# A change to a kernel

A Trainium2 kernel in raw Bass. Each change is traced through the code before it is run; then its result is given, and at the end why.

## The inputs

From the reference program:

~~~python
kernel_name = 'mk_pixart_seq_d2_seqx_r4_7b0447'
~~~

The reference program's inputs, by name, type and shape:

~~~text
x: float32 [8, 112, 256]
ctx_1024: float32 [8, 375, 256]
cond_1024: float32 [8, 256]
L0_xcond_Wq: float32 [256, 256]
L0_xcond_bq: float32 [256]
L0_xcond_Wkv: float32 [256, 512]
L0_xcond_bkv: float32 [512]
L0_xcond_Wp: float32 [256, 256]
L0_xcond_bp: float32 [256]
L0_xcond_Wss_q: float32 [256, 512]
L0_xcond_bss_q: float32 [512]
L0_xcond_Wss_kv: float32 [256, 512]
L0_xcond_bss_kv: float32 [512]
L1_xcond_ada_w: float32 [256, 1536]
L1_xcond_ada_b: float32 [1536]
L1_xcond_qkv_w: float32 [256, 768]
L1_xcond_qkv_b: float32 [768]
L1_xcond_self_o_w: float32 [256, 256]
L1_xcond_self_o_b: float32 [256]
L1_xcond_norm2_g: float32 [256]
L1_xcond_norm2_b: float32 [256]
L1_xcond_q_w: float32 [256, 256]
L1_xcond_q_b: float32 [256]
L1_xcond_kv_w: float32 [256, 512]
L1_xcond_kv_b: float32 [512]
L1_xcond_cross_o_w: float32 [256, 256]
L1_xcond_cross_o_b: float32 [256]
L1_xcond_mlp_w1: float32 [256, 1024]
L1_xcond_mlp_b1: float32 [1024]
L1_xcond_mlp_w2: float32 [1024, 256]
L1_xcond_mlp_b2: float32 [256]
~~~

## The kernel

This version passes the check below. Parts that the changes do not touch are left out, as marked.

~~~python
from contextlib import ExitStack
import numpy as np
import concourse.bass as bass
from concourse import mybir
F32 = mybir.dt.float32
BF16 = mybir.dt.bfloat16
ALU = mybir.AluOpType
ACT = mybir.ActivationFunctionType
AX_X = mybir.AxisListType.X
P = 128
B, T, L, C = 8, 112, 375, 256
H, D = 16, 16
CH = C // P
HC = P // D
# ... lines 15 to 21 left out
NTERM = len(TERMS_K)
WIDE = B * T + P - T
QUAD = 4
DEEP = NTERM * D
AUG = DEEP + 3
MODS = [("q_scale", 1.0), ("q_bias", 0.0), ("kv_scale", 1.0), ("kv_bias", 0.0),
        ("shift_msa", 0.0), ("scale_msa", 1.0), ("shift_mlp", 0.0), ("scale_mlp", 1.0)]
def wait(eng, sem, count):
    if isinstance(count, int) and count <= 0:
        return
    eng.wait_ge(sem, count)
def wait_all(eng, pairs):
    for sem, count in pairs:
        eng.wait_ge(sem, count)
class Parts:
    def __init__(self, tensor, vector, scalar, gpsimd, sync, **more):
        self.tensor, self.vector, self.scalar, self.gpsimd, self.sync = tensor, vector, scalar, gpsimd, sync
        self.more = more
class Room:
    def __init__(self, space):
        self.space, self.at = space, 0
    def take(self, shape, dt=F32):
        words = int(np.prod(shape[1:])) * (2 if dt == BF16 else 4) // 4
        view = self.space[0:shape[0], self.at:self.at + words]
        self.at += words
        if dt == BF16:
            view = view.bitcast(BF16)
        names = "abcd"[:len(shape) - 1]
        if len(names) == 1:
            return view
        return view.rearrange(f"p ({' '.join(names)}) -> p {' '.join(names)}", **dict(zip(names[1:], shape[2:])))
# ... lines 53 to 65 left out
def allocate(nc, ctx, dram):
    sh = Shared()
    def sb(name, shape, dt=F32):
        return ctx.enter_context(nc.sbuf_tensor(name, shape, dt))
    sh.dram = dram
    sh.bank = [ctx.enter_context(nc.psum_tensor(f"bank{i}", [P, 512], F32)) for i in range(8)]
    sh.ident = sb("ident", [P, P])
    sh.ident_bf = sb("ident_bf", [P, P], BF16)
    sh.x = sb("x_tokens", [T, B, C])
    sh.ctx = sb("ctx_tokens", [P, B, NT, C])
    sh.ctx_mean = sb("ctx_mean", [P, B, NT])
    sh.ctx_rstd = sb("ctx_rstd", [P, B, NT])
    sh.silu_t = sb("silu_t", [P, CH, B])
    sh.mod = sb("mod", [P, len(MODS), CH, B])
    gates = [sb(f"gate{g}", [P, B * C]) for g in range(2)]
    sh.gate_space = gates
    sh.gate = [g[0:T, :].rearrange("t (b c) -> t b c", c=C) for g in gates]
    sh.wq0 = sb("wq0", [P, CH, C])
    sh.wkv0 = sb("wkv0", [P, CH, 2 * C])
    sh.wo0 = sb("wo0", [P, CH, C])
    sh.wqkv1 = sb("wqkv1", [P, CH, 3 * C])
    sh.wo1 = sb("wo1", [P, CH, C])
    sh.wq2 = sb("wq2", [P, CH, C])
    sh.wkv2 = sb("wkv2", [P, CH, 2 * C])
    sh.wo2 = sb("wo2", [P, CH, C])
    sh.bcol = sb("bias_columns", [P, 9, CH])
    sh.bhid = sb("bias_hidden", [P, HID // P])
    sh.brow = sb("bias_rows", [P, 7, C])
    sh.q_all = sb("q_stack_all", [AUG, H, WIDE], BF16)
    k_space = sb("k_stack_all", [P, H, WIDE], BF16)
    sh.k_all = k_space[0:AUG]
    mod_w = k_space[:, :, :].rearrange("p h n -> p (h n)").bitcast(F32)
    sh.wss = mod_w[:, 0:CH * 4 * C].rearrange("p (k n) -> p k n", k=CH)
    sh.ctx_t = [mod_w[:, i * CH * L:(i + 1) * CH * L].rearrange("p (c n) -> p c n", c=CH) for i in range(4)]
    at = 4 * CH * L
    sh.w1 = mod_w[:, at:at + CH * HID].rearrange("p (k n) -> p k n", k=CH)
    sh.w2 = mod_w[:, at + CH * HID:at + 2 * CH * HID].rearrange("p (k n) -> p k n", n=C)
    sh.wada = mod_w[:, at:at + CH * 6 * C].rearrange("p (k n) -> p k n", k=CH)
    sh.v_space = sb("v_all", [P, B * H * (D + 1)])
    sh.v_all = sh.v_space[0:T, :].rearrange("t (b h e) -> t b h e", b=B, h=H)
    sh.k_space = sb("k_stack", [P, 2 * H * NT * P // 2])
    stack = Room(sh.k_space)
    sh.k_st = [stack.take([AUG, H, NT * P], BF16) for i in range(2)]
    sh.v_sb = [sb(f"v_tokens{i}", [P, NT, H, D + 1]) for i in range(2)]
# ... lines 110 to 112 left out
def load(nc, sh, ctx, sems, ins):
    def sb(name, shape, dt=F32):
        return ctx.enter_context(nc.sbuf_tensor(name, shape, dt))
# ... lines 116 to 122 left out
        sems.new(n) for n in ("cond_in", "ctx_zero", "zeroed", "ident_set", "half_set"))
    exp_done, silu_step, silu_ready, silu_t_psum, silu_t_ready, mod_psum = (
        sems.new(n) for n in ("exp_done", "silu_step", "silu_ready", "silu_t_psum", "silu_t_ready", "mod_psum"))
    stats_done, aggr_done, veps_done = (sems.new(n) for n in ("stats_done", "aggr_done", "veps_done"))
    sh.mod_in = sems.new("mod_in")
    sh.x_in = sems.new("x_in")
    sh.wq_in = sems.new("wq_in")
    sh.ctx_in = sems.new("ctx_in")
    sh.w_in = sems.new("w_in")
    sh.late_in = sems.new("late_in")
    sh.mod_done = sems.new("mod_done")
    sh.ctx_stats_done = sems.new("ctx_stats_done")
    sh.consts_done = sems.new("consts_done")
# ... lines 136 to 187 left out
    def scalar(act):
        act.wait_ge(cond_in, 16)
        act.activation(e[:, :], cond[:, :], ACT.Exp, scale=-1.0).then_inc(exp_done, 1)
    def vector(dve):
        dve.memset(sh.ctx[96:P, :, NT - 1, :], 0.0).then_inc(ctx_zero, 1)
        dve.wait_ge(exp_done, 1)
        dve.tensor_scalar(den[:, :], e[:, :], 1.0, None, ALU.add).then_inc(silu_step, 1)
        dve.wait_ge(silu_step, 1)
        dve.reciprocal(sig[:, :], den[:, :]).then_inc(silu_step, 1)
        dve.wait_ge(silu_step, 2)
        dve.tensor_tensor(silu[:, :], cond[:, :], sig[:, :], ALU.mult).then_inc(silu_ready, 1)
        dve.wait_ge(silu_t_psum, 1)
        dve.tensor_copy(sh.silu_t[:, :, :], sh.bank[6][:, 0:CH * B].rearrange("p (k b) -> p k b", b=B)).then_inc(silu_t_ready, 1)
# ... lines 201 to 219 left out
    def tensor(pe):
        pe.wait_ge(silu_ready, 1)
        pe.wait_ge(ident_set, 2)
        for k in range(CH):
            last = pe.transpose(sh.bank[6][:, k * B:(k + 1) * B], silu[:, k * P:(k + 1) * P], sh.ident[0:B, 0:B])
# ... lines 225 to 227 left out
        for m in range(4):
            for k in range(CH):
                o = (m * CH + k) * B
                for kk in range(CH):
                    last = pe.matmul(sh.bank[7][:, o:o + B], sh.wss[:, kk, m * C + k * P:m * C + (k + 1) * P],
                                     sh.silu_t[:, kk, :], start=kk == 0, stop=kk == CH - 1)
        last.then_inc(mod_psum, 1)
    return Parts(tensor, vector, scalar, gpsimd, sync, gpsimd_late=gpsimd_late, vector_mod=vector_mod, vector_late=vector_late)
def modulate_second(nc, sh, ctx, sems, ins):
    def sb(name, shape, dt=F32):
        return ctx.enter_context(nc.sbuf_tensor(name, shape, dt))
# ... lines 239 to 242 left out
        sems.new(n) for n in ("ada_bias_in", "ada_mod_psum", "gate_psum", "gates_ready", "gate_dram"))
    sh.gate_in = sems.new("gate_in")
    sh.mod1_done = sems.new("mod1_done")
# ... lines 246 to 259 left out
    def vector(dve):
        dve.wait_ge(bias_in, 16 * 6)
        dve.wait_ge(mod_psum, 1)
        mp = sh.bank[6][:, 0:4 * CH * B].rearrange("p (m k b) -> p m k b", k=CH, b=B)
        for m in range(4):
            for k in range(CH):
                dve.tensor_scalar(sh.mod[:, 4 + m, k, :], mp[:, m, k, :], bmod[:, m, k:k + 1], MODS[4 + m][1], ALU.add, ALU.add).then_inc(sh.mod1_done, 1)
        dve.wait_ge(gate_psum, 1)
        for g in range(2):
            dve.tensor_tensor(gates[:, g, :], sh.bank[7][0:B, g * C:(g + 1) * C], bgate[:, g, :], ALU.add).then_inc(gates_ready, 1)
    def tensor(pe):
        for m in range(4):
            for k in range(CH):
                o = (m * CH + k) * B
                for kk in range(CH):
                    last = pe.matmul(sh.bank[6][:, o:o + B], sh.wada[:, kk, part_at[m] + k * P:part_at[m] + (k + 1) * P],
                                     sh.silu_t[:, kk, :], start=kk == 0, stop=kk == CH - 1)
        last.then_inc(mod_psum, 1)
        for g in range(2):
            for kk in range(CH):
                last = pe.matmul(sh.bank[7][0:B, g * C:(g + 1) * C], sh.silu_t[:, kk, :],
                                 sh.wada[:, kk, gate_at[g]:gate_at[g] + C], start=kk == 0, stop=kk == CH - 1)
        last.then_inc(gate_psum, 1)
    return Parts(tensor, vector, None, None, sync, gate_psum=gate_psum, gates_ready=gates_ready)
def project(nc, sh, ctx, sems, name, eps, scale_of, bias_of, wq, bq, qkv, rooms, tensor_first=(), scalar_first=(), k_first=(), v_first=()):
    N4 = QUAD * T
    QUADS = B // QUAD
    def sb(n, shape, dt=F32):
        return ctx.enter_context(nc.sbuf_tensor(f"{name}_{n}", shape, dt))
    def sem(n):
        return sems.new(f"{name}_{n}")
# ... lines 291 to 304 left out
        sem(n) for n in ("half_set", "qb_set", "stats_done", "aggr_done", "veps_done", "rstd_done", "xn_done"))
    xt_psum, xt_done, proj_psum, v_psum, full_done, v_done, split = (
        sem(n) for n in ("xt_psum", "xt_done", "proj_psum", "v_psum", "full_done", "v_done", "split"))
    written = sem("written")
    stacked = [sem(f"stacked{i}") for i in range(QUADS)]
# ... lines 310 to 313 left out
    def vector_norm(dve, first=()):
# ... lines 315 to 329 left out
    def vector(dve):
        for i in range(QUADS):
            for n, k in enumerate(kinds):
                at = NK * i + n
                dve.wait_ge(full_done, CH * (at + 1))
                wait(dve, written, 16 * (at - NK + 1))
                dve.tensor_copy(part[k][:, 0, :, :], full[k][:, :, :]).then_inc(split, 1)
                dve.wait_ge(split, 4 * at + 1)
                dve.tensor_tensor(rest[:, :, :], full[k][:, :, :], part[k][:, 0, :, :], ALU.subtract).then_inc(split, 1)
                dve.wait_ge(split, 4 * at + 2)
                dve.tensor_copy(part[k][:, 1, :, :], rest[:, :, :]).then_inc(split, 1)
                dve.wait_ge(split, 4 * at + 3)
                dve.tensor_tensor(part[k][:, 2, :, :], rest[:, :, :], part[k][:, 1, :, :], ALU.subtract).then_inc(split, 1)
            if qkv:
                for j in range(0, QUAD, 2):
                    n = 2 * i + j // 2
                    dve.wait_ge(v_psum, n + 1)
                    b = QUAD * i + j
                    dve.tensor_tensor(sh.v_all[:, b:b + 2, :, 0:D],
                                      sh.bank[6 + j // 2][0:T, :].rearrange("t (j h d) -> t j h d", j=2, d=D),
                                      sh.brow[0:T, 2:3, :].rearrange("t o (h d) -> t o h d", d=D).broadcast_to([T, 2, H, D]),
                                      ALU.add).then_inc(v_done, 1)
# ... lines 352 to 356 left out
    def scalar(act):
        act.wait_ge(qb_set, 1)
        wait_all(act, scalar_first)
        for i in range(QUADS):
            for c in range(CH):
                act.wait_ge(xt_psum, CH * i + c + 1)
                for j in range(QUAD):
                    b = QUAD * i + j
                    act.activation(xt[i][:, c, j * T:(j + 1) * T], sh.bank[c][:, j * T:(j + 1) * T], ACT.Identity,
                                   bias=bias_of(c, b), scale=scale_of(c, b)).then_inc(xt_done, 1)
            for n, k in enumerate(kinds):
                at = NK * i + n
                wait(act, split, 4 * (at - NK + 1))
                for m in range(CH):
                    act.wait_ge(proj_psum, CH * at + m + 1)
                    act.activation(full[k][:, m, :], banks_of[k][m][:, 0:N4], ACT.Identity,
                                   bias=bias_col[k][:, m:m + 1], scale=SCALE if k == "q" else 1.0).then_inc(full_done, 1)
    def tensor(pe):
        for i in range(QUADS):
            pe.wait_ge(xn_done, QUAD * (i + 1))
            wait(pe, xt_done, CH * QUAD * i)
            for c in range(CH):
                for j in range(QUAD):
                    last = pe.transpose(sh.bank[c][:, j * T:(j + 1) * T], xn[:, QUAD * i + j, c * P:(c + 1) * P], sh.ident[0:T, 0:T])
                last.then_inc(xt_psum, 1)
# ... lines 382 to 384 left out
            for n, k in enumerate(kinds):
                for m in range(CH):
                    wait(pe, full_done, CH * (NK * (i - 1) + n) + m + 1)
                    for c in range(CH):
                        last = pe.matmul(banks_of[k][m][:, 0:N4], wq[:, c, n * C + m * P:n * C + (m + 1) * P], xt[i][:, c, :],
                                         start=c == 0, stop=c == CH - 1)
                    last.then_inc(proj_psum, 1)
            if qkv:
                if i == 0:
                    wait_all(pe, v_first)
                for j in range(0, QUAD, 2):
                    wait(pe, v_done, 2 * (i - 1) + j // 2 + 1)
                    for jj in (j, j + 1):
                        for c in range(CH):
                            last = pe.matmul(sh.bank[6 + j // 2][0:T, (jj - j) * C:(jj - j + 1) * C], xt[i][:, c, jj * T:(jj + 1) * T],
                                             wq[:, c, 2 * C:3 * C], start=c == 0, stop=c == CH - 1)
                    last.then_inc(v_psum, 1)
    def sync(sp):
        for i in range(QUADS):
            for n, k in enumerate(kinds):
                at = NK * i + n
                sp.wait_ge(split, 4 * (at + 1))
                d = sh.dram[f"{k}_parts"]
                sp.dma_start(d[i].rearrange("t c p n -> p t c n"), part[k][:, :, :, :]).then_inc(written, 16)
                sp.wait_ge(written, 16 * (at + 1))
                if k == "k" and i == 0:
                    wait_all(sp, k_first)
                for s, w in enumerate(terms[k]):
                    sp.dma_start(all_of[k][s * D:(s + 1) * D, :, i * N4:(i + 1) * N4],
                                 d[i, w].rearrange("c (h d) n -> d (c h) n", d=D)).then_inc(stacked[i], 16)
    return Parts(tensor, vector, scalar, gpsimd, sync, vector_norm=vector_norm,
# ... lines 416 to 422 stand in the diff
    GH = 4
    NG = H // GH
    NU = NG * nt
# ... lines 426 to 443 stand in the diff
    pv_sb = sb("pv_sb", [P, NG * T])
    rden = sb("rden", [T, H])
    on = sb("on", [T, C])
    ot = sb("ot", [P, CH, T])
    if gate is not None:
        gated, bog = sb("gated", [T, C]), sb("bog", [T, C])
# ... lines 450 to 456 stand in the diff
    stacked = [[sem(f"stacked{s}{c}") for c in range(CH)] for s in range(2)]
    v_done, w_copied, w_ordered = sem("v_done"), sem("w_copied"), sem("w_ordered")
    v_loaded = [sem(f"v_loaded{s}") for s in range(2)]
    s_psum, max_done, nm_step, nm_psum, nm_done = (sem(n) for n in ("s_psum", "max_done", "nm_step", "nm_psum", "nm_done"))
# ... lines 461 to 468 stand in the diff
    def fill_no(slot, k):
        if isinstance(slot, int):
            return sum(has_fill(s, j) for s in range(-3, slot) for j in range(6)) + sum(has_fill(slot, j) for j in range(k))
        return 6 * slot + 12 + k
    def pe_fill(pe, slot, k, par):
        wait(pe, fill_read, fill_no(slot, k))
        if k in (K0, K1):
            m = k - K0
            for c in range(CH):
                ins_ = pe.matmul(cx[:, 0:L], wkv[:, c, m * P:(m + 1) * P], ct[par][:, c, :], start=c == 0, stop=c == CH - 1)
        elif k in (V0, V1):
            for t in ((0, 1) if k == V0 else (2,)):
                rows = keys[t]
                for c in range(CH):
                    ins_ = pe.matmul(cx[0:rows, (t % 2) * C:(t % 2 + 1) * C], ct[1 - par][:, c, t * P:t * P + rows], wkv[:, c, C:2 * C],
                                     start=c == 0, stop=c == CH - 1)
        else:
            c = k - T0
            if c == 0:
                wait(pe, xn_done, NT * (slot + 4))
            for t, rows in enumerate(keys):
                ins_ = pe.transpose(cx[:, t * P:t * P + rows], xn[0:rows, t, c * P:(c + 1) * P], sh.ident[0:rows, 0:rows])
# ... lines 491 to 498 stand in the diff
                pe.wait_ge(stacked[par][1], cnt * 16 * NTERM)
            wait(pe, max_done, NS * b + (i - 2 if i else 0))
            for h in range(i * HS, (i + 1) * HS):
                o = (h - i * HS) * T
                w = L if cross else T
                keys_h = sh.k_st[par][0:DEEP, h, 0:w] if cross else sh.k_all[0:DEEP, h, bass.ds(b * T, T)]
                ins_ = pe.matmul(score[i % 3][:, o:o + w], sh.q_all[0:DEEP, h, bass.ds(b * T, P)], keys_h, start=True, stop=True)
# ... lines 506 to 512 stand in the diff
        if u == 0:
            pe.wait_ge(nm_in[par], 16 * cnt)
        wait(pe, exp_done, NU * b + u - 1)
        for j in range(GH):
            h = g * GH + j
            keys_h = sh.k_st[par][0:AUG, h, t * P:(t + 1) * P] if cross else sh.k_all[0:AUG, h, bass.ds(b * T, P)]
            ins_ = pe.matmul(score_t[u % 2][:, j * T:(j + 1) * T], keys_h, sh.q_all[0:AUG, h, bass.ds(b * T, T)],
                             start=True, stop=True)
        ins_.then_inc(st_psum, 1)
    def pe_values(pe, b, slot, par, u, cnt):
        g, t = u // nt, u % nt
        if u == 0:
            wait(pe, pv_read, b)
            if cross:
                pe.wait_ge(v_done, NT * (b + 1))
            else:
                pe.wait_ge(v_loaded[par], 16 * cnt)
        pe.wait_ge(exp_done, NU * b + u + 1)
        rows = keys[t]
        for j in range(GH):
            h = g * GH + j
# ... lines 534 to 545 stand in the diff
        elif step == 1:
            pe.wait_ge(on_done, b + 1)
            for c in range(CH):
                ins_ = pe.transpose(tb[:, c * T:(c + 1) * T], on[:, c * P:(c + 1) * P], sh.ident[0:T, 0:T])
            ins_.then_inc(tail2, 1)
        else:
            pe.wait_ge(ot_done, b + 1)
# ... lines 553 to 564 stand in the diff
                pe_scores(pe, b + LAG, (par + LAG) % 2, S_AT[u], S_AT[u + 1], cnt[1])
                if u == MAX_AT:
                    pe_max_t(pe, b + LAG)
            if has_e and u > 0:
                pe_values(pe, b, b, par, u - 1, cnt[0])
    def act_slot(act, b, par, cnt, has_e, has_s, has_tail):
        for u in range(NU + 1):
            if has_e and u < NU:
                rows = keys[u % nt]
                act.wait_ge(st_psum, NU * b + u + 1)
                wait(act, pv_psum, NU * b + u - 1)
                act.activation(prob[u % 2][0:rows, :], score_t[u % 2][0:rows, 0:GH * T], ACT.Exp).then_inc(exp_done, 1)
            if has_s and cross and u == LOAD_MAX_AT:
                load_max(act, b + LAG, (par + LAG) % 2)
            if has_tail and TAIL_AT.get(u) == 1:
                act.wait_ge(tail2, b)
                act.activation(ot[:, :, :], tb[:, 0:CH * T].rearrange("p (c n) -> p c n", c=CH), ACT.Copy).then_inc(ot_done, 1)
            if FILL_AT.get(u) in (K0, K1) and has_fill(b, K0):
                m = FILL_AT[u] - K0
                act.wait_ge(fill_psum, fill_no(b, K0 + m) + 1)
                act.activation(kf[:, m, :], cx[:, 0:L], ACT.Identity, bias=bk[:, m:m + 1])
                wait(act, stacked[par][m], 16 * NTERM * cnt[0])
                act.activation(kp[par][:, 0, m, :], cx[:, 0:L], ACT.Identity, bias=bk[:, m:m + 1]).then_inc(fill_read, 1)
            if cross and u in MID_AT and has_fill(b, K0):
                m = MID_AT[u]
                act.wait_ge(rest_done, CH * (b + 2) + m + 1)
                act.activation(kp[par][:, 1, m, :], kr[:, m, :], ACT.Copy).then_inc(mid_done, 1)
            if FILL_AT.get(u) in (V0, V1) and has_fill(b, V0):
                k = FILL_AT[u]
                act.wait_ge(fill_psum, fill_no(b, k) + 1)
                wait(act, pv_psum, NU * b)
                for t in ((0, 1) if k == V0 else (2,)):
                    rows = keys[t]
                    last = act.activation(sh.v_sb[1 - par][0:rows, t, :, 0:D],
                                          cx[0:rows, (t % 2) * C:(t % 2 + 1) * C].rearrange("p (h d) -> p h d", d=D), ACT.Copy)
                last.then_inc(fill_read, 1)
            if FILL_AT.get(u) in (T0, T1) and has_fill(b, T0):
                c = FILL_AT[u] - T0
                act.wait_ge(fill_psum, fill_no(b, T0 + c) + 1)
                if ln:
                    act.activation(ct[1 - par][:, c, :], cx[:, 0:L], ACT.Identity, bias=sh.mod[:, 3, c, bass.ds(b + 3, 1)],
                                   scale=sh.mod[:, 2, c, bass.ds(b + 3, 1)]).then_inc(fill_read, 1)
                else:
                    act.activation(ct[1 - par][:, c, :], cx[:, 0:L], ACT.Copy).then_inc(fill_read, 1)
        if has_e:
            act.wait_ge(pv_psum, NU * b + NU)
            wait(act, tail1, b)
            act.activation(pv_sb[:, :], pv[:, 0:NG * T], ACT.Copy).then_inc(pv_read, 1)
    def dve_norm_context(dve, b):
        if not isinstance(b, int) or b > 0:
            dve.wait_ge(fill_psum, fill_no(b - 4, T1) + 1)
        for t in range(NT):
            x_in = sh.ctx[:, bass.ds(b, 1), t, :]
            if ln:
# ... lines 619 to 622 left out
    def dve_slot(dve, b, par, cnt, has_e, has_s, has_tail, norm_next):
        for u in range(NU + 1):
            if has_tail and TAIL_AT.get(u) == 0:
                dve.wait_ge(tail1, b)
                tp = tb[0:T, :].rearrange("t (h e) -> t h e", e=32)
                dve.reciprocal(rden[:, :], tp[:, :, D]).then_inc(rden_done, 1)
                dve.wait_ge(rden_done, b)
                dve.tensor_tensor(on[:, :].rearrange("t (h d) -> t h d", d=D), tp[:, :, 0:D],
                                  rden[:, :].rearrange("t (h o) -> t h o", o=1).broadcast_to([T, H, D]), ALU.mult).then_inc(on_done, 1)
            if has_tail and TAIL_AT.get(u) == 2:
                xb = sh.x[:, bass.ds(b - 1, 1), :].rearrange("t o c -> t (o c)")
# ... lines 634 to 645 stand in the diff
                    dve.wait_ge(s_psum, NS * n + i + 1)
                    if i == 0:
                        wait(dve, nm_step, 4 * n)
                    w = L if cross else T
                    dve.tensor_reduce(nmax[:, i * HS:(i + 1) * HS], score[i % 3][0:T, 0:HS * w].rearrange("t (h k) -> t h k", k=w),
                                      AX_X, ALU.max, negate=True).then_inc(max_done, 1)
            if has_s and u == MAX_AT:
                dve.wait_ge(max_done, NS * (n + 1))
                wait(dve, nm_psum, n)
                dve.tensor_copy(nparts[:, 0, :], nmax[:, :]).then_inc(nm_step, 1)
                dve.wait_ge(nm_step, 4 * n + 1)
                dve.tensor_tensor(nrest[:, :], nmax[:, :], nparts[:, 0, :], ALU.subtract).then_inc(nm_step, 1)
                dve.wait_ge(nm_step, 4 * n + 2)
                dve.tensor_copy(nparts[:, 1, :], nrest[:, :]).then_inc(nm_step, 1)
                dve.wait_ge(nm_step, 4 * n + 3)
# ... lines 661 to 667 stand in the diff
        if has_e:
            xb = sh.x[:, bass.ds(b, 1), :].rearrange("t o c -> t (o c)")
            if gate is None:
                pool.tensor_tensor(xb, xb, sh.brow[0:T, bo_row, :], ALU.add).then_inc(base_done, 1)
            else:
                wait(pool, base_done, b)
                pool.tensor_tensor(bog[:, :], sh.gate[gate][:, bass.ds(b, 1), :].rearrange("t o c -> t (o c)"),
                                   sh.brow[0:T, bo_row, :], ALU.mult).then_inc(bog_done, 1)
                pool.wait_ge(bog_done, b + 1)
                pool.tensor_tensor(xb, xb, bog[:, :], ALU.add).then_inc(base_done, 1)
        if cross and has_fill(b, K0):
            for m in range(CH):
                n = CH * (b + 2) + m
                pool.wait_ge(fill_read, fill_no(b, K0 + m) + 1)
                pool.tensor_tensor(kr[:, m, :], kf[:, m, :], kp[par][:, 0, m, :], ALU.subtract).then_inc(rest_done, 1)
                pool.wait_ge(mid_done, n + 1)
                pool.tensor_tensor(kp[par][:, 2, m, :], kr[:, m, :], kp[par][:, 1, m, :], ALU.subtract).then_inc(split[m], 3)
        if cross and has_fill(b, V0):
            for t, k in enumerate((V0, V0, V1)):
                if t != 1:
                    pool.wait_ge(fill_read, fill_no(b, k) + 1)
                v = sh.v_sb[1 - par][0:keys[t], t, :, 0:D]
                pool.tensor_tensor(v, v, sh.brow[0:keys[t], bv_row, :].rearrange("p (h d) -> p h d", d=D), ALU.add).then_inc(v_done, 1)
    def sp_load_half(sp, b, par, c):
        wait(sp, st_psum, NU * (b - 2) + (NU // 2) * (c + 1))
        sp.wait_ge(split[c], 3 * (b + 1))
        for s, w in enumerate(TERMS_K):
            sp.dma_start(sh.k_st[par][s * D:(s + 1) * D, c * HC:(c + 1) * HC, 0:L], kp[par][:, w, c, :]).then_inc(stacked[par][c], 16)
    def load_max(eng, b, par):
        eng.wait_ge(nm_done, b + 1)
        eng.dma_start(sh.q_all[DEEP:AUG, :, bass.ds(b * T, T)], nm_t[par][:, :]).then_inc(nm_in[par], 16)
    def sp_load_values(sp, b, par):
        wait(sp, pv_psum, NU * (b - 1))
        sp.dma_start(sh.v_sb[par][0:T, 0, :, :], sh.v_all[:, bass.ds(b, 1), :, :]).then_inc(v_loaded[par], 16)
    def sp_slot(sp, b, par, cnt, has_s, has_load):
        if has_load and cross:
            sp_load_half(sp, b + 2, par, 0)
        elif has_load:
            sp_load_values(sp, b + 2, par)
        if has_s and not cross:
# ... lines 708 to 759 stand in the diff
    with ExitStack() as ctx:
        semaphores = ctx.enter_context(Semaphores(nc))
        def sb(n, shape, dt=F32):
            return ctx.enter_context(nc.sbuf_tensor(f"mlp_{n}", shape, dt))
        def sem(n):
            return semaphores.new(f"mlp_{n}")
        w1, w2 = sh.w1, sh.w2
        stats, mv, veps, half, rstd, pause = sb("stats", [T, 2, 6]), sb("mv", [T, 2, 2]), sb("veps", [T, 2]), sb("half", [T, 2]), sb("rstd", [T, 2]), sb("pause", [T, 1])
        xn = sb("xn", [T, 2, C])
# ... lines 769 to 771 left out
        half_set, stats_done, aggr_done, veps_done, rstd_done, xn_done = (
            sem(n) for n in ("half_set", "stats_done", "aggr_done", "veps_done", "rstd_done", "xn_done"))
        xt_psum, xt_done, h_psum, hid_done, y_psum, y_step, stored = (
            sem(n) for n in ("xt_psum", "xt_done", "h_psum", "hid_done", "y_psum", "y_step", "stored"))
        xt_bank, y_bank = sh.bank[0], sh.bank[7]
        def norm(dve, p):
# ... lines 778 to 784 left out
            dve.tensor_scalar(veps[:, :], mv[:, :, 1], 1e-6, None, ALU.add).then_inc(veps_done, 1)
            dve.wait_ge(rstd_done, p + 1)
            wait(dve, xt_psum, p)
# ... lines 788 to 790 left out
        def modulate(dve, p):
            dve.wait_ge(xt_psum, p + 1)
            for c in range(CH):
                for j in range(2):
                    o = (c * 2 + j) * T
                    dve.tensor_scalar(xt[:, c, j * T:(j + 1) * T], xt_bank[:, o:o + T], sh.mod[:, 7, c, bass.ds(2 * p + j, 1)],
                                      sh.mod[:, 6, c, bass.ds(2 * p + j, 1)], ALU.mult, ALU.add).then_inc(xt_done, 1)
        def finish(dve, p):
            dve.wait_ge(y_psum, p + 1)
            dve.tensor_tensor(y[:, :, :], y_bank[0:T, :].rearrange("t (j c) -> t j c", j=2),
                              sh.brow[0:T, 6:7, :].broadcast_to([T, 2, C]), ALU.add).then_inc(y_step, 1)
            dve.wait_ge(y_step, 3 * p + 1)
            dve.tensor_tensor(yg[:, :, :], y[:, :, :], sh.gate[1][:, bass.ds(2 * p, 2), :], ALU.mult).then_inc(y_step, 1)
            dve.wait_ge(y_step, 3 * p + 2)
            wait(dve, stored, 16 * p)
            dve.tensor_tensor(yo[:, :, :], yg[:, :, :], sh.x[:, bass.ds(2 * p, 2), :], ALU.add).then_inc(y_step, 1)
        def transposes(pe, p):
            pe.wait_ge(xn_done, 2 * p + 2)
            wait(pe, xt_done, 4 * p)
            for c in range(CH):
                for j in range(2):
                    o = (c * 2 + j) * T
                    last = pe.transpose(xt_bank[:, o:o + T], xn[:, j, c * P:(c + 1) * P], sh.ident[0:T, 0:T])
            last.then_inc(xt_psum, 1)
        def first_matmuls(pe, p):
            pe.wait_ge(xt_done, 4 * p + 4)
            for m in range(NH):
                wait(pe, hid_done, NH * p + m - 3)
                for c in range(CH):
                    last = pe.matmul(sh.bank[1 + m % 4][:, 0:N2], w1[:, c, m * P:(m + 1) * P], xt[:, c, :],
                                     start=c == 0, stop=c == CH - 1)
                last.then_inc(h_psum, 1)
        def second_matmuls(pe, p):
            wait(pe, y_step, 3 * p - 2)
            for j in range(2):
                for m in range(NH):
                    if j == 0:
                        pe.wait_ge(hid_done, NH * p + m + 1)
                    last = pe.matmul(y_bank[0:T, j * C:(j + 1) * C], hid[:, m, j * T:(j + 1) * T], w2[:, m, :],
                                     start=m == 0, stop=m == NH - 1)
            last.then_inc(y_psum, 1)
        with nc.Block() as block:
# ... lines 833 to 858 left out
            def _(act):
                def hidden(p):
                    for m in range(NH):
                        act.wait_ge(h_psum, NH * p + m + 1)
                        if m == 0:
                            wait(act, y_psum, p)
# ... lines 865 to 881 left out
def modulation(sh, m):
    return lambda c, b: sh.mod[:, m, c, b:b + 1]
def first_layer(nc, sh, ins):
    with ExitStack() as ctx:
        sems = ctx.enter_context(Semaphores(nc))
        ld = load(nc, sh, ctx, sems, ins)
        NM = 4 * CH
        pj = project(nc, sh, ctx, sems, "p0", 1e-5, modulation(sh, 0), modulation(sh, 1), sh.wq0, sh.bcol[:, 0, :], False,
                     {"xn": Room(sh.v_space), "xt": Room(sh.gate_space[0]), "full": Room(sh.gate_space[1]), "rest": Room(sh.gate_space[1][:, 1024:])},
# ... lines 891 to 905 stand in the diff
        def _(pool):
# ... lines 907 to 917 stand in the diff
            ld.vector(dve)
            pj.more["vector_norm"](dve, [(sh.wq_in, 16 * 8)])
# ... lines 920 to 930 stand in the diff
        sems = ctx.enter_context(Semaphores(nc))
        md = modulate_second(nc, sh, ctx, sems, ins)
        stack = Room(sh.k_space)
        pj = project(nc, sh, ctx, sems, "p1", 1e-6, modulation(sh, 5), modulation(sh, 4), sh.wqkv1, sh.bcol[:, 2, :], True,
                     {n: stack for n in ("full", "rest", "part")},
                     scalar_first=[(sh.mod1_done, 4 * CH)], k_first=[(md.more["gate_psum"], 1)],
# ... lines 937 to 943 stand in the diff
        def _(sp):
            md.sync(sp)
            pj.sync(sp)
            at.sync(sp)
        @block.gpsimd
        def _(pool):
            pj.gpsimd(pool)
            pool.wait_ge(md.more["gate_psum"], 1)
            pool.memset(sh.k_all[:, :, B * T:], 0.0).then_inc(sh.pad_set, 1)
            pool.memset(sh.v_all[:, :, :, D:D + 1], 1.0).then_inc(sh.pad_set, 1)
            pool.wait_ge(sh.pad_set, 2)
            pool.memset(sh.k_all[96:AUG, :, :], 1.0).then_inc(sh.pad_set, 1)
            pool.wait_ge(sh.pad_set, 3)
            at.gpsimd(pool)
        @block.scalar
        def _(act):
            pj.scalar(act)
            at.scalar(act)
        @block.vector
        def _(dve):
            pj.more["vector_norm"](dve)
            md.vector(dve)
            pj.vector(dve)
            at.vector(dve)
        @block.tensor
        def _(pe):
            md.tensor(pe)
            pj.tensor(pe)
            pe.wait_ge(sh.pad_set, 3)
            at.tensor(pe)
def cross_attention(nc, sh, ins):
    with ExitStack() as ctx:
        sems = ctx.enter_context(Semaphores(nc))
        mlp_in = sems.new("mlp_in")
# ... lines 978 to 1007 stand in the diff
    dram = {
        "q_parts": nc.dram_tensor("q_parts", (B // QUAD, 3, CH, P, QUAD * T), BF16, kind="Internal").ap(),
        "k_parts": nc.dram_tensor("k_parts", (B // QUAD, 3, CH, P, QUAD * T), BF16, kind="Internal").ap(),
        "gate": nc.dram_tensor("gate_rows", (B, 2, C), F32, kind="Internal").ap(),
    }
    with ExitStack() as ctx:
        sh = allocate(nc, ctx, dram)
        first_layer(nc, sh, ins)
        self_attention(nc, sh, ins)
# ... lines 1017 to 1034 left out
~~~

## The check

Each version is built for the chip and then run in the instruction-level simulator with its race detector on. The run must end, and the outputs must be finite and agree with the reference within bounds. A version can fail by a data race, a semaphore race, a deadlock, NaN or inf, wrong values, a read of memory that it has not written, or a refusal by the build. The simulator fills memory that was never written with NaN and refuses most reads of bytes that still belong to an earlier tile.

## Change 1, to the kernel above

~~~diff
--- before.py
+++ after.py
@@ -416,7 +416,7 @@
                  stacked=stacked, stacked_count=16 * NTERM * NK,
                  banks_read=[(full_done, CH * NK * QUADS)] + ([(v_done, 2 * QUADS)] if qkv else []),
                  x_read=[(xn_done, B)])
-def attend(nc, sh, ctx, sems, name, cross, ln, wkv, bk, bv_row, wo, bo_row, gate, stacks, first):
+def attend(nc, sh, ctx, sems, name, cross, ln, wkv, bk, bv_row, wo, bo_row, gate, stacks, first, ahead=None):
     keys = KEYS if cross else [T]
     nt = len(keys)
     nk = sum(keys)
@@ -426,18 +426,19 @@
     HS = 1 if cross else 4
     NS = H // HS
     LAG = 1 if cross else 2
-    S_AT = [0, 3, 6, 8, 11, 14, 16, 16, 16, 16, 16, 16, 16, 16] if cross else [0, 1, 2, 3, 4, 4]
+    S_AT = [0, 3, 6, 8, 11, 14, 16, 16, 16, 16, 16, 16, 16, 16] if cross else [0, 2, 4, 4, 4, 4]
     K0, K1, V0, V1, T0, T1 = range(6)
     FILL_AT = {0: K0, 2: K1, 7: V0, 9: V1, 10: T0, 12: T1} if cross else {}
     MID_AT = {3: 0, 5: 1}
     LOAD_MAX_AT = 8
-    MAX_AT = 7 if cross else 4
-    TAIL_AT = {1: 0, 3: 1, 5: 2} if cross else {1: 0, 2: 1, 3: 2}
+    MAX_AT = 7 if cross else 3
+    TAIL_AT = {1: 0, 3: 1, 5: 2} if cross else {0: 0, 2: 1, 4: 2}
     def sb(n, shape, dt=F32):
         return ctx.enter_context(nc.sbuf_tensor(f"{name}_{n}", shape, dt))
     def sem(n):
         return sems.new(f"{name}_{n}")
     score, score_t, pv, cx, tb = [sh.bank[0], sh.bank[1], sh.bank[7]], [sh.bank[2], sh.bank[3]], sh.bank[4], sh.bank[5], sh.bank[6]
+    nm_bank = (tb if cross else cx)[:, CH * T:CH * T + T // 2].bitcast(BF16)
     prob = [sb(f"prob{i}", [P, GH * T]) for i in range(2)]
     nmax, nrest, nparts = sb("nmax", [T, H]), sb("nrest", [T, H]), sb("nparts", [T, P // H, H], BF16)
     nm_t = [sb(f"nm_t{i}", [3 * H, T], BF16) for i in range(2)]
@@ -450,7 +451,7 @@
     if cross:
         xn = sb("xn", [P, NT, C])
         ct, kf, kr = sh.ctx_t[0:2], sh.ctx_t[2], sh.ctx_t[3]
-        kp = [Room(sh.v_space).take([P, 3, CH, L], BF16), sb("kp", [P, 3, CH, L], BF16)]
+        kp = [sb("kp", [P, 3, CH, L], BF16), Room(sh.v_space).take([P, 3, CH, L], BF16)]
     xn_done, fill_psum, fill_read, rest_done, mid_done = (
         sem(n) for n in ("xn_done", "fill_psum", "fill_read", "rest_done", "mid_done"))
     split = [sem(f"split{c}") for c in range(CH)]
@@ -461,8 +462,8 @@
     nparts_set, pad_set = sem("nparts_set"), sem("pad_set")
     nm_in = [sem(f"nm_in{s}") for s in range(2)]
     st_psum, exp_done, pv_psum, pv_read = (sem(n) for n in ("st_psum", "exp_done", "pv_psum", "pv_read"))
-    tail1, rden_done, on_done, tail2, ot_done, tail3, fin, base_done, bog_done, gated_done = (
-        sem(n) for n in ("tail1", "rden_done", "on_done", "tail2", "ot_done", "tail3", "fin", "base_done", "bog_done", "gated_done"))
+    tail1, rden_done, on_done, tail2, ot_done, tail3, tb_free, base_done, bog_done, gated_done = (
+        sem(n) for n in ("tail1", "rden_done", "on_done", "tail2", "ot_done", "tail3", "tb_free", "base_done", "bog_done", "gated_done"))
     def has_fill(slot, k):
         b = slot + (2 if k in (K0, K1) else 1 if k in (V0, V1) else 3)
         return not isinstance(slot, int) or 0 <= b < B
@@ -491,8 +492,8 @@
         ins_.then_inc(fill_psum, 1)
     def pe_scores(pe, b, par, lo, hi, cnt):
         for i in range(lo, hi):
-            if i == 0 and isinstance(b, int) and b < 2:
-                pe.wait_ge(stacks.more["stacked"][b], stacks.more["stacked_count"])
+            if i == 0 and isinstance(b, int) and b == 0:
+                pe.wait_ge(stacks.more["stacked"][0], stacks.more["stacked_count"])
             if cross and i == 0:
                 pe.wait_ge(stacked[par][0], cnt * 16 * NTERM)
             if cross and i * HS == HC:
@@ -506,7 +507,8 @@
             ins_.then_inc(s_psum, 1)
     def pe_max_t(pe, b):
         pe.wait_ge(nm_step, 4 * b + 4)
-        pe.transpose(tb[:, CH * T:CH * T + T // 2].bitcast(BF16), nparts[:, :, :].rearrange("t a h -> t (a h)"),
+        wait(pe, nm_done, b)
+        pe.transpose(nm_bank, nparts[:, :, :].rearrange("t a h -> t (a h)"),
                      sh.ident_bf[0:T, 0:T]).then_inc(nm_psum, 1)
     def pe_scores_t(pe, b, par, u, cnt):
         g, t = u // nt, u % nt
@@ -534,12 +536,12 @@
             ins_ = pe.matmul(pv[32 * j:32 * j + D + 1, g * T:(g + 1) * T], sh.v_sb[par][0:rows, t, h, :],
                              prob[u % 2][0:rows, j * T:(j + 1) * T], start=t == 0, stop=t == nt - 1)
         ins_.then_inc(pv_psum, 1)
-    def pe_tail(pe, b, step, last):
+    def pe_tail(pe, b, step):
         if step == 0:
             pe.wait_ge(pv_read, b + 1)
-            pe.wait_ge(nm_done, B if last else b + 1 + LAG)
-            if last:
-                wait(pe, fin, b)
+            pe.wait_ge(tb_free, b + 1)
+            if cross:
+                pe.wait_ge(nm_done, min(b + 2, B) if isinstance(b, int) else b + 2)
             for g in range(NG):
                 ins_ = pe.transpose(tb[0:T, g * P:(g + 1) * P], pv_sb[:, g * T:(g + 1) * T], sh.ident[:, :])
             ins_.then_inc(tail1, 1)
@@ -553,12 +555,12 @@
             for c in range(CH):
                 ins_ = pe.matmul(tb[0:T, 0:C], ot[:, c, :], wo[:, c, :], start=c == 0, stop=c == CH - 1)
             ins_.then_inc(tail3, 1)
-    def pe_slot(pe, b, par, cnt, has_e, has_s, has_tail, tail_last=False):
+    def pe_slot(pe, b, par, cnt, has_e, has_s, has_tail):
         for u in range(NU + 1):
             if has_e and u < NU:
                 pe_scores_t(pe, b, par, u, cnt[0])
             if has_tail and u in TAIL_AT:
-                pe_tail(pe, b - 1, TAIL_AT[u], tail_last)
+                pe_tail(pe, b - 1, TAIL_AT[u])
             if u in FILL_AT and has_fill(b, FILL_AT[u]):
                 pe_fill(pe, b, FILL_AT[u], par)
             if has_s:
@@ -634,12 +636,12 @@
                 dve.wait_ge(tail3, b)
                 dve.wait_ge(base_done, b)
                 if gate is None:
-                    dve.tensor_tensor(xb, tb[0:T, 0:C], xb, ALU.add).then_inc(fin, 1)
+                    dve.tensor_tensor(xb, tb[0:T, 0:C], xb, ALU.add).then_inc(tb_free, 1)
                 else:
                     dve.tensor_tensor(gated[:, :], tb[0:T, 0:C], sh.gate[gate][:, bass.ds(b - 1, 1), :].rearrange("t o c -> t (o c)"),
                                       ALU.mult).then_inc(gated_done, 1)
                     dve.wait_ge(gated_done, b)
-                    dve.tensor_tensor(xb, gated[:, :], xb, ALU.add).then_inc(fin, 1)
+                    dve.tensor_tensor(xb, gated[:, :], xb, ALU.add).then_inc(tb_free, 1)
             if has_s:
                 n = b + LAG
                 for i in range(S_AT[u], S_AT[u + 1]):
@@ -661,7 +663,7 @@
                 dve.tensor_tensor(nparts[:, 2, :], nrest[:, :], nparts[:, 1, :], ALU.subtract).then_inc(nm_step, 1)
                 dve.wait_ge(nm_psum, n + 1)
                 wait(dve, nm_in[(par + LAG) % 2], 16 * (cnt[1] - 1))
-                dve.tensor_copy(nm_t[(par + LAG) % 2][:, :], tb[0:3 * H, CH * T:CH * T + T // 2].bitcast(BF16)).then_inc(nm_done, 1)
+                dve.tensor_copy(nm_t[(par + LAG) % 2][:, :], nm_bank[0:3 * H, :]).then_inc(nm_done, 1)
             if norm_next and u == MAX_AT:
                 dve_norm_context(dve, b + 3)
     def pool_slot(pool, b, par, has_e):
@@ -708,52 +710,73 @@
             load_max(sp, b + LAG, (par + LAG) % 2)
         if has_load and cross:
             sp_load_half(sp, b + 2, par, 1)
-    def pipeline(eng, slot):
-        def peeled(b):
+    AHEAD = (-3, -2) if cross else ()
+    def within(b, ahead):
+        return not isinstance(b, int) or 0 <= b + ahead < B
+    def run(slot, slots):
+        for b in slots:
             slot(b, b % 2, (b // 2 + 1, (b + LAG) // 2 + 1))
-        for b in range(-3, 1):
-            peeled(b)
+    def run_main(eng, slot, before_loop=()):
+        run(slot, range(-1 if cross else -2, 1))
+        wait_all(eng, before_loop)
         with eng.Fori(0, 2) as i:
             slot(2 * i + 1, 1, (i + 1, i + 2))
             slot(2 * i + 2, 0, (i + 2, i + 1 + LAG))
-        for b in range(5, B + 1):
-            peeled(b)
-    def within(b, ahead):
-        return not isinstance(b, int) or 0 <= b + ahead < B
+        run(slot, range(5, B + 1))
+    def on_tensor(pe):
+        return lambda b, par, cnt: pe_slot(pe, b, par, cnt, within(b, 0), within(b, LAG), within(b, -1))
+    def on_scalar(act):
+        return lambda b, par, cnt: act_slot(act, b, par, cnt, within(b, 0), within(b, LAG), within(b, -1))
+    def on_vector(dve):
+        return lambda b, par, cnt: dve_slot(dve, b, par, cnt, within(b, 0), within(b, LAG), within(b, -1), cross and within(b, 3))
+    def on_gpsimd(pool):
+        return lambda b, par, cnt: pool_slot(pool, b, par, within(b, 0))
+    def on_sync(sp):
+        return lambda b, par, cnt: sp_slot(sp, b, par, cnt, within(b, LAG), within(b, 2))
+    def tensor_ahead(pe):
+        wait_all(pe, ahead["tensor"])
+        pe.wait_ge(w_ordered, CH)
+        run(on_tensor(pe), AHEAD)
+    def scalar_ahead(act):
+        wait_all(act, ahead["scalar"])
+        run(on_scalar(act), AHEAD)
+    def vector_ahead(dve):
+        wait_all(dve, ahead["vector"])
+        w_heads = kr[:, :, 0:C]
+        dve.tensor_copy(w_heads, wkv[:, :, 0:C]).then_inc(w_copied, 1)
+        dve.wait_ge(w_copied, 1)
+        for c in range(CH):
+            dve.tensor_copy(wkv[:, c, 0:C].rearrange("p (m d h) -> p m d h", m=CH, h=HC),
+                            w_heads[:, c, :].rearrange("p (m h d) -> p m d h", m=CH, d=D)).then_inc(w_ordered, 1)
+        run(on_vector(dve), AHEAD)
+    def gpsimd_ahead(pool):
+        run(on_gpsimd(pool), AHEAD)
+    def sync_ahead(sp):
+        run(on_sync(sp), AHEAD)
     def tensor(pe):
         wait_all(pe, first["tensor"])
         pe.wait_ge(nparts_set, 3 if cross else 1)
+        run_main(pe, on_tensor(pe), [(stacks.more["stacked"][1], stacks.more["stacked_count"])])
+    def scalar(act):
+        run_main(act, on_scalar(act))
+    def vector(dve):
+        dve.memset(nparts[:, 3:5, :], 0.0).then_inc(nparts_set, 1)
+        dve.memset(nparts[:, 5:, :], 0.0).then_inc(tb_free, 1)
         if cross:
-            pe.wait_ge(w_ordered, CH)
-        pipeline(pe, lambda b, par, cnt: pe_slot(pe, b, par, cnt, within(b, 0), within(b, LAG), within(b, -1),
-                                                 isinstance(b, int) and b + LAG > B))
-    def scalar(act):
-        wait_all(act, first["scalar"])
-        pipeline(act, lambda b, par, cnt: act_slot(act, b, par, cnt, within(b, 0), within(b, LAG), within(b, -1)))
-    def vector(dve):
-        wait_all(dve, first["vector"])
-        dve.memset(nparts[:, 3:, :], 0.0).then_inc(nparts_set, 1)
-        if cross:
-            w_heads = kr[:, :, 0:C]
-            dve.tensor_copy(w_heads, wkv[:, :, 0:C]).then_inc(w_copied, 1)
-            dve.wait_ge(w_copied, 1)
-            for c in range(CH):
-                dve.tensor_copy(wkv[:, c, 0:C].rearrange("p (m d h) -> p m d h", m=CH, h=HC),
-                                w_heads[:, c, :].rearrange("p (m h d) -> p m d h", m=CH, d=D)).then_inc(w_ordered, 1)
             for s in range(2):
                 dve.memset(sh.k_st[s][:, :, L:], 0.0).then_inc(pad_set, 1)
             dve.wait_ge(pad_set, 2)
             for s in range(2):
                 dve.memset(sh.k_st[s][DEEP:AUG, :, :], 1.0).then_inc(nparts_set, 1)
-        pipeline(dve, lambda b, par, cnt: dve_slot(dve, b, par, cnt, within(b, 0), within(b, LAG), within(b, -1),
-                                                   cross and within(b, 3)))
+        run_main(dve, on_vector(dve))
     def gpsimd(pool):
         wait_all(pool, first["gpsimd"])
-        pipeline(pool, lambda b, par, cnt: pool_slot(pool, b, par, within(b, 0)))
+        run_main(pool, on_gpsimd(pool))
     def sync(sp):
         wait_all(sp, first["sync"])
-        pipeline(sp, lambda b, par, cnt: sp_slot(sp, b, par, cnt, within(b, LAG), within(b, 2)))
-    return Parts(tensor, vector, scalar, gpsimd, sync)
+        run_main(sp, on_sync(sp))
+    return Parts(tensor, vector, scalar, gpsimd, sync, tensor_ahead=tensor_ahead, vector_ahead=vector_ahead,
+                 scalar_ahead=scalar_ahead, gpsimd_ahead=gpsimd_ahead, sync_ahead=sync_ahead)
 def phase_mlp(nc, sh, ins, out):
     N2 = 2 * T
     NH = HID // P
@@ -891,15 +914,16 @@
                      tensor_first=[(sh.wq_in, 16 * 8)], scalar_first=[(sh.mod_done, NM)])
         w_all = 16 * 13
         at = attend(nc, sh, ctx, sems, "a0", True, True, sh.wkv0, sh.bcol[:, 1, :], 0, sh.wo0, 1, None, pj, {
-            "tensor": pj.more["banks_read"] + [(sh.mod_done, NM), (sh.w_in, w_all), (sh.consts_done, 4)],
-            "scalar": [(sh.consts_done, 4)],
-            "vector": [(sh.ctx_stats_done, 2), (sh.w_in, w_all)], "sync": [],
-            "gpsimd": pj.more["x_read"] + [(sh.w_in, w_all), (sh.consts_done, 4)]})
+            "tensor": pj.more["banks_read"] + [(sh.consts_done, 4)],
+            "gpsimd": pj.more["x_read"], "sync": []}, {
+            "tensor": [(sh.w_in, w_all), (sh.mod_done, NM)], "scalar": [(sh.mod_done, NM), (sh.w_in, w_all)],
+            "vector": [(sh.ctx_stats_done, 2), (sh.w_in, w_all)]})
         block = ctx.enter_context(nc.Block())
         @block.sync
         def _(sp):
             ld.sync(sp)
             pj.sync(sp)
+            at.more["sync_ahead"](sp)
             at.sync(sp)
             sp.wait_ge(sh.late_in, 16 * 6)
         @block.gpsimd
@@ -907,11 +931,13 @@
             ld.gpsimd(pool)
             pj.gpsimd(pool)
             ld.more["gpsimd_late"](pool)
+            at.more["gpsimd_ahead"](pool)
             at.gpsimd(pool)
         @block.scalar
         def _(act):
             ld.scalar(act)
             pj.scalar(act)
+            at.more["scalar_ahead"](act)
             at.scalar(act)
         @block.vector
         def _(dve):
@@ -920,11 +946,13 @@
             ld.more["vector_mod"](dve)
             pj.vector(dve)
             ld.more["vector_late"](dve)
+            at.more["vector_ahead"](dve)
             at.vector(dve)
         @block.tensor
         def _(pe):
             ld.tensor(pe)
             pj.tensor(pe)
+            at.more["tensor_ahead"](pe)
             at.tensor(pe)
 def self_attention(nc, sh, ins):
     with ExitStack() as ctx:
@@ -937,7 +965,7 @@
                      v_first=[(sh.mod1_done, 4 * CH), (md.more["gates_ready"], 2)])
         sh.pad_set = sems.new("pad_set")
         at = attend(nc, sh, ctx, sems, "a1", False, False, None, None, 2, sh.wo1, 3, 0, pj, {
-            "tensor": pj.more["banks_read"], "scalar": [], "vector": [], "gpsimd": pj.more["x_read"] + [(sh.gate_in, 32)],
+            "tensor": pj.more["banks_read"], "gpsimd": pj.more["x_read"] + [(sh.gate_in, 32)],
             "sync": pj.more["banks_read"] + [(sh.pad_set, 3)]})
         block = ctx.enter_context(nc.Block())
         @block.sync
@@ -978,30 +1006,35 @@
         pj = project(nc, sh, ctx, sems, "p2", 1e-6, lambda c, b: sh.bcol[:, 4, c:c + 1], lambda c, b: sh.bcol[:, 5, c:c + 1],
                      sh.wq2, sh.bcol[:, 6, :], False, {"xn": Room(sh.v_space), "xt": Room(sh.gate_space[0])})
         at = attend(nc, sh, ctx, sems, "a2", True, False, sh.wkv2, sh.bcol[:, 7, :], 4, sh.wo2, 5, None, pj, {
-            "tensor": pj.more["banks_read"], "scalar": [], "vector": [], "gpsimd": pj.more["x_read"], "sync": []})
+            "tensor": pj.more["banks_read"], "gpsimd": pj.more["x_read"], "sync": []}, {"tensor": [], "scalar": [], "vector": []})
         block = ctx.enter_context(nc.Block())
         @block.sync
         def _(sp):
             sp.dma_start(sh.w1, ins["L1_xcond_mlp_w1"].rearrange("(k p) n -> p k n", p=P)).then_inc(mlp_in, 16)
             sp.dma_start(sh.w2, ins["L1_xcond_mlp_w2"].rearrange("(k p) n -> p k n", p=P)).then_inc(mlp_in, 16)
+            at.more["sync_ahead"](sp)
             pj.sync(sp)
             at.sync(sp)
             sp.wait_ge(mlp_in, 32)
         @block.gpsimd
         def _(pool):
             pj.gpsimd(pool)
+            at.more["gpsimd_ahead"](pool)
             at.gpsimd(pool)
         @block.scalar
         def _(act):
+            at.more["scalar_ahead"](act)
             pj.scalar(act)
             at.scalar(act)
         @block.vector
         def _(dve):
+            at.more["vector_ahead"](dve)
             pj.more["vector_norm"](dve)
             pj.vector(dve)
             at.vector(dve)
         @block.tensor
         def _(pe):
+            at.more["tensor_ahead"](pe)
             pj.tensor(pe)
             at.tensor(pe)
 def build(nc, ins, out):
~~~

### Trace

1. Hunks in order.
- `attend` gains `ahead`.
- For self-attention, `S_AT`, `MAX_AT` and `TAIL_AT` move. `nm_bank` is `tb` (bank 6) for cross and `cx` (bank 5) for self.
- `kp` swaps: `kp[0]` is private, `kp[1]` lies in `v_space`.
- `fin` becomes `tb_free`.
- `pe_scores` waits only for `stacked[0]`, at batch 0.
- `pe_max_t` adds `wait(pe, nm_done, b)`, and `pe_tail` gets new waits.
- DVE increments `tb_free` at the tail's end, and copies from `nm_bank`.
- `pipeline` splits into `run` over `AHEAD` and `run_main`. The callers place the ahead parts and shrink their wait lists.

2. `tb_free`. DVE's `dve.memset(nparts[:, 5:, :], 0.0).then_inc(tb_free, 1)` gives 1, and each tail adds 1. `pe_tail(b)` waits for b + 1: batch 0 needs 1, batch 3 needs 4 (tails 0 to 2), batch 7 needs 8. Only DVE increments it, so the count is unambiguous, and each bank 6 tail starts after the previous one was read.

3. Does PE read `nparts[:, 5:]` before that memset? `pe_max_t(0)` waits `nm_step` 4, and for self only `nparts_set` 1. The four `nm_step` increments come from DVE instructions behind both memsets. The Trainium skill's TensorE page calls the VectorE queue strict FIFO. The chain has several waited ops after the memset, so its bytes have landed. PE reads 3:5, 5: and 0:3 complete.

4. Cross use of bank 6. The tail of batch b runs in slot b + 1 and waits `nm_done` `min(b+2, B)`. Slot b transposed batch b + 1, so the count is b + 2; for batch 7 it is 8. All are reached before that tail. In the reverse direction, `pe_max_t` at u=7 needs `nm_step`, which DVE raises after its u=5 read of `tb`. Both directions are ordered.

5. Self use of bank 5. There are no fills (`FILL_AT` empty), `banks_read` is waited first, and `wait(pe, nm_done, b)` orders the overwrite after DVE's copy. `nm_bank` is columns 224 to 280, bitcast to 112 bf16 columns. The transpose of [112,128] fills [128,112], and `nm_bank[0:3 * H, :]` is [48,112], matching `nm_t`. Legal shapes.

6. Self schedule, NU=4, NS=4, LAG=2.
- u=0: PE does scores_t 0, tail 0, scores 0 and 1. DVE does its tail, then maxima 0 and 1.
- u=1: scores 2 and 3. Score 3 reuses bank 0 and waits `max_done` NS·b+1, the maximum of score 0.
- u=2: tail 1. ACT at u=2 does its exp, then waits `tail2`.
- u=3: `pe_max_t`, against DVE's `nm_step` chain.
- u=4: tail 2, needing `ot_done` from u=2.

Could tail 0 at u=0 stall? It needs `pv_read` b+1 from ACT's end of the previous slot; that needs `pv_psum` from PE's u=4 of the previous slot, already issued. It also needs `tb_free` from DVE's previous u=4. DVE waits `tail1` at u=0, and PE issues it without needing DVE's current slot. No cycle. Index 5 of `S_AT` exists for u=4.

7. `stacked[1]` is deferred to `before_loop`. Scores read `bass.ds(b * T, P)`, 128 columns, so batch 3 reads 336 to 464, past quad 0's 448. Is batch 3 scored before the loop? Cross slots -1, 0 score batches 0, 1. Self slots -2, -1, 0 score batches 0, 1, 2, where batch 2 ends at 352. Batch 3 is first touched inside `Fori`. The wait in `run_main` closes it.

8. Ahead slots, cross. Slot -3 (par 1): T0, T1 for batch 0 into `ct[0]`. Slot -2 (par 0): K0, K1 for batch 0 from `ct[0]` into `kp[0]`, T0, T1 for batch 1 into `ct[1]`. PE K0 waits `fill_read` 2, T0 waits 4. DVE norms batches 0 and 1, the second after `fill_psum` 2. SP loads `k_st[0]` halves after `split[c]` 3. Slot -1 then continues the same counts from `run_main`.

9. Is `kp` safe? `kp[0]` is private, so in a2 it does not touch p2's `xn` in `v_space`. `kp[1]` is first written in slot -1 by ACT, after `pj.scalar` waited every `xt_psum`, hence after PE's reads of `xn`. GpSimd's term follows `fill_read` and `mid_done`. That explains the swap and settles it.

10. a2 deadlock question: ACT ahead waits `rest_done` in slot -2, which comes from `gpsimd_ahead` behind `pj.gpsimd`; SP ahead waits `split` before `pj.sync`; ACT is thus held before `pj.scalar`. If `pj.gpsimd` needed ACT's or SP's projection work, this would lock. Its body is left out. Printed signs: `qb_set` is waited by ACT and `rstd_done` belongs to the norm. DVE ahead needs only PE fills 1, 2 and reaches `vector_norm`, so GpSimd can be served from DVE. No printed line closes a cycle.

11. Buffers in a0. `ct` and `kf` overlay `wss` (words 0 to 2048); `scalar_ahead` waits `mod_done`, after the matmuls that read `wss`. `kr` starts at 2250, clear of it. `w_heads` in `kr` is reread before `w_ordered`; PE waits `w_ordered`, and GpSimd's `kr` write comes after `fill_read`.

12. Dropped waits in a0. GpSimd lost `w_in` and `consts_done`; its `brow` reads start in slot -1 after `fill_read`, behind PE's and ACT's `w_in`. ACT lost `consts_done`; its `v_sb` writes follow V fills that PE issues after `first["tensor"]` with `consts_done` 4. Covered transitively.

13. `k_st` memsets now run after, or beside, the SP load of `k_st[0]`. The load covers rows 0:DEEP, columns 0:L; the memsets cover columns L: and rows DEEP:AUG. Is any byte shared? None. PE reads `k_st` only after `nparts_set` 3 and its `stacked` waits.

14. Bank 5 in ahead. a0's ahead writes `cx` without `banks_read`, and a2's ACT may read it while p2 runs. `banks_of` is left out. The printed project banks are 0 and 1 for transposes and 6, 7 for values; no line shows q on 5.

15. Weighing. No fault was found in the printed lines. Remaining doubt sits in `pj.gpsimd` (deadlock) and `banks_of` (bank 5). The riskiest new access is ACT's ahead write into `kp[0]` while p2's `xn` is live, closed by `kp = [sb("kp", ...), Room(sh.v_space)...]`. The forecast is a pass.

Verdict before the run: it passes the check (chance of passing: 80 in 100).

### Result

The version failed with a data race.

~~~text
RaceCondition: Single-core race (core 0)
WRITE(k_stack) without proper synchronization with prior op WRITE(k_stack) which is DVE instruction #110, but this WRITE is only synchronized with DVE instructions through #104. The current op is SDMA packets on HWDGE queue of SP (qSPDynamicHW) engines 0,1,2,3,4,5,6,7,8,9,10,11,12,13,14,15 (#53 on engine 0).
The two writes touch different bytes of one aligned 4-byte SBUF block, which the hardware read-modify-writes as a unit.
Prior Instruction I-1149 : DVE Memset out=[dt.bfloat16@k_stack_set+375:[[12288, 99], [384, 16], [1, 9]]] mode=Const constant=0  update:S[a0_pad_set]++1
Current Instruction I-111 :  SP DMACopy wait:S[a0_split0]>=3 out=[dt.bfloat16@k_stack_set:[[12288, 16], [384, 8], [1, 375]]] in=[dt.bfloat16@a0_kp_set:[[2250, 128], [1, 1], [1, 375]]] queue=qSPDynamicHW mode=Copy oob_is_err=True cce_op=AluOpType.bypass single_packet=False ant_dge_precooked=False  update:S[a0_stacked00]+=16
~~~

## Trying a fix

The SP load of `k_st[0]`, waiting `a0_split0` >= 3, writes bf16 columns 0 to 374. The prior DVE memset, instruction #110, writes columns 375 to 383. `L` is odd, so elements 374 and 375 share one aligned 4-byte word, and the load is ordered only after DVE #104. The diff put `sp_load_half` for batch 0 in slot -2, inside `sync_ahead`, but left the memsets in `vector`, behind DVE's ahead slots. Trace step 13 compared bytes, not words. The memsets must precede the chain DVE `xn_done`, PE `fill_psum`, ACT `fill_read`, GpSimd `split`, SP. Placing them in `vector_ahead` before `run` restores the old order for both stacks, in a0 and a2, without a new semaphore. The memset of rows DEEP:AUG overlaps the pad columns, so it moves too, behind `pad_set` 2.

~~~diff
--- before.py
+++ after.py
@@ -749,4 +749,9 @@
             dve.tensor_copy(wkv[:, c, 0:C].rearrange("p (m d h) -> p m d h", m=CH, h=HC),
                             w_heads[:, c, :].rearrange("p (m h d) -> p m d h", m=CH, d=D)).then_inc(w_ordered, 1)
+        for s in range(2):
+            dve.memset(sh.k_st[s][:, :, L:], 0.0).then_inc(pad_set, 1)
+        dve.wait_ge(pad_set, 2)
+        for s in range(2):
+            dve.memset(sh.k_st[s][DEEP:AUG, :, :], 1.0).then_inc(nparts_set, 1)
         run(on_vector(dve), AHEAD)
     def gpsimd_ahead(pool):
@@ -763,10 +768,4 @@
         dve.memset(nparts[:, 3:5, :], 0.0).then_inc(nparts_set, 1)
         dve.memset(nparts[:, 5:, :], 0.0).then_inc(tb_free, 1)
-        if cross:
-            for s in range(2):
-                dve.memset(sh.k_st[s][:, :, L:], 0.0).then_inc(pad_set, 1)
-            dve.wait_ge(pad_set, 2)
-            for s in range(2):
-                dve.memset(sh.k_st[s][DEEP:AUG, :, :], 1.0).then_inc(nparts_set, 1)
         run_main(dve, on_vector(dve))
     def gpsimd(pool):
~~~

DVE now issues the memsets before the first `xn_done`, so every `split` count that SP waits for lies behind them. `nparts_set` still totals 3 for cross and 1 for self. In a2 the memsets run before p2, whose printed rooms do not use `k_space`; a left-out default placement is a small risk. A second fault, such as bank 5 or `pj.gpsimd` order in a2, could have been hidden. A pass is the likelier outcome. Chance of passing: 80 in 100.

The patched version passed the check.

The run confirms that the moved memsets remove the race and that no fault behind it stops the check; the patched version was not run on a chip. The patch cures the fault. "The memsets must precede the chain" is too strong: with the pad memsets anywhere in `vector_ahead`, SP could instead wait for `pad_set` at 2 before its first load. That wait would not do with the memsets left in `vector`. In a2, DVE reaches `vector` only after `pj.vector`, which waits for `written` at 16, and SP raises `written` only in `pj.sync`, behind `sync_ahead`, so the two would deadlock. DVE's ahead slots now start behind the memsets, the 1.0 ones included, which the shared word did not require. The rest of the change stays.

## Why change 1 failed

The rule is the message's own: an aligned 4-byte SBUF word is read, modified and written as a unit, so a DMA and a memset that write different bytes in it need an order. Before the change, the memsets and `dve.wait_ge(pad_set, 2)` preceded `pipeline`, and with it every norm that led to the load.

Chip: unclear. The Trainium skill's SBUF page reports exact bytes for DMAs at bf16 addresses 2 bytes past a 4-byte boundary, which does not settle two concurrent writes to one word. If the rule holds there, key 374 or the pad could be lost.

The trace in hindsight. Step 13 went wrong: "Is any byte shared? None." It saw that the memsets "now run after, or beside, the SP load", then closed on disjoint bytes and never computed the boundary. `0:L` against `L:` puts the edge at byte 750 of the row, in the middle of a 4-byte word. The printed waits show no order: `sp_load_half` waits only on `st_psum` and `split[c]`, and in the failing version the `pad_set` that `attend` makes is awaited by DVE alone. The step looked for PE's ordering against the memsets (`nparts_set` 3) and not SP's.

Step 8 walked the SP load through `split[c]` 3 without asking what that value says about the DVE memsets that used to come first. Step 15 then named `kp[0]` as the riskiest access and passed over this one. The 1.0 memsets of rows `DEEP:AUG` lie on partitions that the load does not write, so that part of step 13 stands. The patched version's pass also bears out steps 9 and 10: neither `kp` nor the a2 order stopped it.

To carry over. When a change alters the order of two writes to neighbouring bytes of one partition, such as a DMA and the memset that fills the rest of its row, find the wait that orders the two. If there is none, compute the byte of the seam: an odd count of two-byte elements from an aligned start makes them share a 4-byte word, which the checker treats as one write unit when one write is a DMA's and the other a memset's.
